# A change to a kernel

A Trainium2 kernel in Tile for eight cores. Each change is traced through the code before it is run; then its result is given, and at the end why.

## The inputs

From the reference program:

~~~python
kernel_name = 'mk_adj_ffn_d1_adj_r2_748388'
~~~

The reference program's inputs, by name, type and shape, before any split over the cores:

~~~text
x: bfloat16 [128, 128, 384]
adj: bfloat16 [128, 128, 128]
L0_gnn_Wl: bfloat16 [2, 384, 384]
L0_gnn_bl: bfloat16 [2, 384]
L0_gnn_Ws: bfloat16 [2, 384, 384]
L0_gnn_bs: bfloat16 [2, 384]
L0_gnn_Wr: bfloat16 [2, 384, 384]
L0_gnn_br: bfloat16 [2, 384]
L0_gnn_ln_w: bfloat16 [2, 384]
L0_gnn_ln_b: bfloat16 [2, 384]
L0_ffn_enc_w: bfloat16 [384, 64]
L0_ffn_enc_b: bfloat16 [64]
L0_ffn_sw_w: bfloat16 [64, 8]
L0_ffn_sw_b: bfloat16 [8]
L0_ffn_w1: bfloat16 [8, 384, 64]
L0_ffn_b1: bfloat16 [8, 64]
L0_ffn_w2: bfloat16 [8, 64, 384]
L0_ffn_b2: bfloat16 [8, 384]
~~~

## The kernel

This version passes the check below.

~~~python
import concourse.bass as bass
import concourse.tile as tile
from concourse import mybir
from concourse.masks import make_identity
A = mybir.ActivationFunctionType
Op = mybir.AluOpType
F32 = mybir.dt.float32
BF = mybir.dt.bfloat16
X = mybir.AxisListType.X
P = 128
D = 384
KC = 3
GPC = 16
NP = GPC // 2
E = 8
R = 64
S_U = float(D) ** -0.5
BIG = 1.0e30
HS = 386
COL = 2.0**-15
S_SQ = 1e-6 / COL
S_LN = 1.0 / (D * S_SQ * S_SQ)
def input_shard_spec():
    ax = ("core_a", "core_b", "hbm")
    return {"x": (ax, None, None), "adj": (ax, None, None)}
def kernel(tc, ins, outs):
    nc = tc.nc
    V, G, S, T = nc.vector, nc.gpsimd, nc.scalar, nc.tensor
    out = outs[0]
    from contextlib import ExitStack
    with ExitStack() as es:
        cst = es.enter_context(tc.sbuf_pool(name="cst", bufs=1))
        wk = es.enter_context(tc.sbuf_pool(name="wk", bufs=4))
        sm = es.enter_context(tc.sbuf_pool(name="sm", bufs=8))
        ps_w = es.enter_context(tc.psum_pool(name="psw", bufs=2))
        ps_c = es.enter_context(tc.psum_pool(name="psc", bufs=3))
        ps_u = es.enter_context(tc.psum_pool(name="psu", bufs=1))
        ps_t = es.enter_context(tc.psum_pool(name="pst", bufs=2))
        every = [nc.dram_tensor(f"every{i}", [8, P, 2 * D], BF) for i in range(NP)]
        cc = es.enter_context(
            tc.collective(replica_groups=[list(range(8))], shared_outs=[t[:] for t in every], sems=NP)
        )
        LN_EXP = "natural_log_exp_and_others"
        S.preload_act_table_set(LN_EXP)
        ident = cst.tile([P, P], BF, name="ident")
        make_identity(nc, ident[:])
        ones = cst.tile([P, P], BF, name="ones")
        V.memset(ones[:], 1.0)
        xin = ins["x"].rearrange("g n d -> n g d")
        adjin = ins["adj"].rearrange("g n m -> n g m")
        xt = {}
        at = {}
        def load_pair(p):
            xt[p] = cst.tile([P, 2, D], BF, name=f"x{p}")
            at[p] = cst.tile([P, 2, P], BF, name=f"a{p}")
            nc.sync.dma_start(out=xt[p][:], in_=xin[:, 2 * p : 2 * p + 2, :])
            nc.sync.dma_start(out=at[p][:], in_=adjin[:, 2 * p : 2 * p + 2, :])
        wraw = {}
        WN = ["L0_gnn_Wl", "L0_gnn_Wr", "L0_gnn_Ws"]
        BN = ["L0_gnn_bl", "L0_gnn_br", "L0_gnn_bs"]
        load_pair(0)
        def load_w(l, eng):
            for m in range(3):
                t = wk.tile([P, KC, D], BF, name=f"wraw{m}", bufs=1)
                eng.dma_start(out=t[:], in_=ins[WN[m]][l].rearrange("(c p) k -> p c k", p=P))
                wraw[(l, m)] = t
        load_w(0, nc.scalar)
        bias = cst.tile([P, 2, 3, HS], BF, name="bias")
        gb = cst.tile([P, 2, D], BF, name="gb")
        for l in range(2):
            for m in range(3):
                nc.sync.dma_start(out=bias[:, l, m, :D], in_=ins[BN[m]][l : l + 1, :].to_broadcast([P, D]))
        for p in range(1, NP):
            load_pair(p)
        nc.sync.dma_start(out=gb[:, 0, :], in_=ins["L0_gnn_ln_w"][1:2, :].to_broadcast([P, D]))
        nc.sync.dma_start(out=gb[:, 1, :], in_=ins["L0_gnn_ln_b"][1:2, :].to_broadcast([P, D]))
        load_w(1, nc.scalar)
        mask = cst.tile([P, 3, P], BF, name="mask")
        V.memset(mask[:, 0:2, :], 1.0)
        G.affine_select(out=mask[:, 0, :], in_=mask[:, 0, :], compare_op=Op.is_gt, fill=0.0, base=0,
                        pattern=[[-1, P]], channel_multiplier=1)
        G.affine_select(out=mask[:, 1, :], in_=mask[:, 1, :], compare_op=Op.is_gt, fill=0.0, base=0,
                        pattern=[[1, P]], channel_multiplier=-1)
        V.tensor_copy(mask[:, 2, :], ident[:])
        epst = cst.tile([P, 1], F32, name="epst")
        V.memset(epst[:], 1e-5)
        zc = cst.tile([P, 2], BF, name="zc")
        zf = cst.tile([P, 2], F32, name="zf")
        V.memset(zf[:], 1e-10 * COL)
        V.tensor_copy(zc[:, 0:1], zf[:, 0:1])
        V.tensor_copy(zf[:, 1:2], zc[:, 0:1])
        V.tensor_tensor(zf[:, 0:1], zf[:, 0:1], zf[:, 1:2], Op.subtract)
        V.tensor_copy(zc[:, 1:2], zf[:, 0:1])
        gbt = cst.tile([P, 2, KC], BF, name="gbt")
        nc.sync.dma_start(out=gbt[:, 0, :], in_=ins["L0_gnn_ln_w"][0].rearrange("(k p) -> p k", p=P))
        nc.sync.dma_start(out=gbt[:, 1, :], in_=ins["L0_gnn_ln_b"][0].rearrange("(k p) -> p k", p=P))
        gbf = cst.tile([P, 2, KC], F32, name="gbf")
        V.tensor_copy(gbf[:], gbt[:])
        NHW = 8
        hw = [cst.tile([P, 3, HS], BF, name=f"hw{i}") for i in range(NHW)]
        for t in hw:
            V.memset(t[:, :, D:HS], COL)
        bsum = cst.tile([P, 6], F32, name="bsum")
        V.reduce_sum(bsum[:], bias[:, :, :, :D].rearrange("p l m d -> p (l m) d"), X)
        V.tensor_scalar(bsum[:], bsum[:], 1.0 / D, None, Op.mult)
        for l in range(2):
            for m in range(3):
                V.tensor_scalar(bias[:, l, m, :D], bias[:, l, m, :D], bsum[:, l * 3 + m : l * 3 + m + 1], None,
                                Op.subtract)
        WT = {}
        def prep_w(l):
            for m in range(3):
                wt = cst.tile([P, KC, D], BF, name=f"wt{l}{m}")
                WT[(l, m)] = wt
                ws = sm.tile([P, KC], F32, name="wsum")
                raw = wraw[(l, m)]
                for k in range(KC):
                    tp = ps_t.tile([P, 2 * D], BF, name="tp")
                    for c in range(KC):
                        T.transpose(tp[:, c * P : (c + 1) * P], raw[:, c, k * P : (k + 1) * P], ident[:])
                    S.activation(wt[:, k, :], tp[:, :D], A.Copy, accum_out=ws[:, k : k + 1])
                V.tensor_scalar(ws[:], ws[:], 1.0 / D, None, Op.mult)
                for k in range(KC):
                    V.tensor_scalar(wt[:, k, :], wt[:, k, :], ws[:, k : k + 1], None, Op.subtract)
        w1 = cst.tile([P, KC, E * R], BF, name="w1")
        w2 = cst.tile([P, 4, D], BF, name="w2")
        b2 = cst.tile([P, D], BF, name="b2")
        mb = cst.tile([P, E, R], BF, name="mb")
        wr = cst.tile([P, KC, E], BF, name="wr")
        br = cst.tile([P, E], F32, name="br")
        desc = cst.tile([P, 4, E], F32, name="desc")
        ohp = [cst.tile([P, 4, P], BF, name=f"ohp{i}") for i in range(2)]
        oht = [cst.tile([P, 4 * P], BF, name=f"oht{i}") for i in range(2)]
        def prep_ffn():
            for k in range(KC):
                nc.scalar.dma_start(
                    out=w1[:, k, :].rearrange("p (e r) -> p e r", e=E),
                    in_=ins["L0_ffn_w1"][:, k * P : (k + 1) * P, :].rearrange("e p r -> p e r"),
                )
            nc.scalar.dma_start(
                out=w2[:], in_=ins["L0_ffn_w2"].rearrange("e r h -> (e r) h").rearrange("(c p) h -> p c h", p=P)
            )
            V.memset(b2[:], 0.0)
            nc.scalar.dma_start(out=b2[0:E, :], in_=ins["L0_ffn_b2"][:, :])
            V.memset(mb[:], 0.0)
            b1t = cst.tile([E, R], BF, name="b1t")
            nc.scalar.dma_start(out=b1t[:], in_=ins["L0_ffn_b1"][:, :])
            V.tensor_copy(mb[0:E], b1t[:, None, :].to_broadcast([E, E, R]))
            G.affine_select(out=mb[0:E], in_=mb[0:E], compare_op=Op.is_equal, fill=-BIG, base=0,
                            pattern=[[-1, E], [0, R]], channel_multiplier=1)
            ew = cst.tile([P, KC, P], BF, name="ew")
            V.memset(ew[:], 0.0)
            nc.scalar.dma_start(out=ew[:, :, :R], in_=ins["L0_ffn_enc_w"].rearrange("(c p) r -> p c r", p=P))
            swp = cst.tile([P, E], BF, name="swp")
            V.memset(swp[:], 0.0)
            nc.scalar.dma_start(out=swp[0:R, :], in_=ins["L0_ffn_sw_w"][:, :])
            ebc = cst.tile([P, P], BF, name="ebc")
            V.memset(ebc[:], 0.0)
            ebr = cst.tile([R, 1], BF, name="ebr")
            nc.scalar.dma_start(out=ebr[:], in_=ins["L0_ffn_enc_b"].rearrange("(r o) -> r o", o=1))
            V.tensor_copy(ebc[0:R, :], ebr[:].to_broadcast([R, P]))
            sbb = cst.tile([P, E], BF, name="sbb")
            nc.scalar.dma_start(out=sbb[:], in_=ins["L0_ffn_sw_b"].rearrange("(o e) -> o e", o=1).to_broadcast([P, E]))
            tp = ps_t.tile([P, 2 * D], BF, name="tp")
            for k in range(KC):
                T.transpose(tp[:, k * P : (k + 1) * P], ew[:, k, :], ident[:])
            ewt = cst.tile([P, KC, P], BF, name="ewt")
            V.tensor_copy(ewt[:].rearrange("p k r -> p (k r)"), tp[:, :D])
            rp = ps_c.tile([P, 512], F32, name="ctx")
            for k in range(KC):
                T.matmul(rp[:, k * E : (k + 1) * E], ewt[:, k, :], swp[:], start=True, stop=True)
            T.matmul(rp[:, 3 * E : 4 * E], ebc[:], swp[:], start=True, stop=True)
            V.tensor_copy(wr[:].rearrange("p k e -> p (k e)"), rp[:, : 3 * E])
            V.tensor_tensor(br[:], rp[:, 3 * E : 4 * E], sbb[:], Op.add)
            G.iota(desc[:], pattern=[[0, 4], [-1, E]], base=E, channel_multiplier=0,
                   allow_small_or_imprecise_dtypes=True)
            for i in range(2):
                G.memset(ohp[i][:], 0.0)
                G.memset(oht[i][:], 0.0)
        def rsqrt(dst, src, scale, bias):
            t = sm.tile([P, 2], F32, name="ln")
            if bias is None:
                S.activation(t[:], src, A.Ln, scale=scale)
            else:
                S.activation(t[:], src, A.Ln, scale=scale, bias=bias)
            S.activation(dst, t[:], A.Exp, scale=-0.5)
        def layernorm(src, dst):
            st = sm.tile([P, 2, 6], F32, name="st")
            mv = sm.tile([P, 2, 2], F32, name="mv")
            rs = sm.tile([P, 2], F32, name="rs")
            for g in range(2):
                V.bn_stats(st[:, g, :], src[:, g, :])
                V.bn_aggr(mv[:, g, :], st[:, g, :])
            rsqrt(rs[:], mv[:, :, 1], 1.0, epst[:])
            for g in range(2):
                V.tensor_scalar(dst[:, g, :], src[:, g, :], mv[:, g, 0:1], rs[:, g : g + 1], Op.subtract, Op.mult)
        def transposed(src, dst_ap):
            tp = ps_t.tile([P, 2 * D], BF, name="tp")
            for k in range(KC):
                for g in range(2):
                    T.transpose(tp[:, (2 * k + g) * P : (2 * k + g + 1) * P], src[:, g, k * P : (k + 1) * P], ident[:])
            S.activation(dst_ap, tp[:].rearrange("p (k g i) -> p k g i", k=KC, g=2), A.Copy)
        def adj_prep(p):
            tp = ps_t.tile([P, 2 * D], BF, name="tp")
            for g in range(2):
                T.transpose(tp[:, g * P : (g + 1) * P], at[p][:, g, :], ident[:])
            ajt = wk.tile([P, 2, P], BF, name="ajt")
            S.activation(ajt[:].rearrange("p g i -> p (g i)"), tp[:, : 2 * P], A.Copy)
            am = wk.tile([P, 2, 3, P], BF, name="am")
            for g in range(2):
                G.tensor_tensor(am[:, g], ajt[:, g, None, :].to_broadcast([P, 3, P]), mask[:], Op.mult)
            return am
        def chain_after(mm, first):
            tc.add_manual_dep(mm.ins, first.ins.name,
                              mybir.DependencyInfo(mybir.DependencyClass.NoSync, mybir.DependencyReason.DATA),
                              reason="bank clear first")
        def gnn_layer(p, l, hT, am, res):
            up = ps_u.tile([P, 512], F32, name="up")
            first = None
            for g in range(2):
                for k in range(KC):
                    mm = T.matmul(up[:, g * P : (g + 1) * P], hT[:, k, g, :], hT[:, k, g, :],
                                  start=(g == 0 and k == 0), stop=False, skip_group_check=True)
                    if first is None:
                        first = mm
                    else:
                        chain_after(mm, first)
            mx = sm.tile([P, 2], F32, name="mx")
            V.reduce_max(mx[:], up[:, : 2 * P].rearrange("p (g i) -> p g i", g=2), X)
            nd = wk.tile([P, 2, P], BF, name="nd")
            for g in range(2):
                V.tensor_scalar(nd[:, g, :], ident[:], mx[:, g : g + 1], -1.0, Op.mult, Op.mult)
            yield
            hts = []
            def project(g):
                ht = hw[(2 * (2 * p + l) + g) % NHW]
                hts.append(ht)
                for m in range(3):
                    wp = ps_w.tile([P, 512], F32, name="wp")
                    for k in range(KC):
                        T.matmul(wp[:, :D], hT[:, k, g, :], WT[(l, m)][:, k, :], start=(k == 0), stop=(k == KC - 1))
                    if (m + g) % 2 == 0:
                        S.activation(ht[:, m, :D], wp[:, :D], A.Copy)
                        G.tensor_tensor(ht[:, m, :D], ht[:, m, :D], bias[:, l, m, :D], Op.add)
                    else:
                        V.tensor_tensor(ht[:, m, :D], wp[:, :D], bias[:, l, m, :D], Op.add)
            project(0)
            T.matmul(up[:, : 2 * P], ones[:], nd[:].rearrange("p g i -> p (g i)"), start=False, stop=True,
                     skip_group_check=True)
            et = wk.tile([P, 2, P], BF, name="et")
            S.activation(et[:].rearrange("p g i -> p (g i)"), up[:, : 2 * P], A.Exp, scale=S_U)
            pt = wk.tile([P, 2, 3, P], BF, name="pt")
            for g in range(2):
                V.tensor_tensor(pt[:, g], et[:, g, None, :].to_broadcast([P, 3, P]), am[:, g], Op.mult)
            yield
            project(1)
            yield
            ssq = sm.tile([P, 2], F32, name="ssq")
            ctxs = []
            for g in range(2):
                cx = ps_c.tile([P, 512], F32, name="ctx")
                ctxs.append(cx)
                mm0 = T.matmul(cx[:, : D + 1], pt[:, g, 0, :], hts[g][:, 0, : D + 1], start=True, stop=False,
                               skip_group_check=True)
                for z in range(2):
                    chain_after(T.matmul(cx[:, D : D + 1], et[:, g, :], zc[:, z : z + 1], start=False, stop=False,
                                         skip_group_check=True), mm0)
                for m in (1, 2):
                    chain_after(T.matmul(cx[:, : D + 1], pt[:, g, m, :], hts[g][:, m, : D + 1], start=False,
                                         stop=(m == 2), skip_group_check=True), mm0)
                sq = wk.tile([P, HS], BF, name="sq")
                S.activation(sq[:, : D + 1], cx[:, : D + 1], A.Square, scale=S_SQ, accum_out=ssq[:, g : g + 1])
            rs = sm.tile([P, 2], F32, name="rs2")
            rsqrt(rs[:], ssq[:], S_LN, None)
            if l == 0:
                cs = wk.tile([P, 2, D], BF, name="cs")
                dg = wk.tile([P, 2, P], BF, name="dg")
                for g in range(2):
                    S.activation(cs[:, g, :], ctxs[g][:, :D], A.Copy)
                for g in range(2):
                    V.tensor_scalar(dg[:, g, :], ident[:], rs[:, g : g + 1], None, Op.mult)
                yield
                hT2 = wk.tile([P, KC, 2, P], BF, name="hT")
                for ks in ((0, 1), (2,)):
                    tp = ps_t.tile([P, 512], F32, name="tp")
                    for k in ks:
                        for g in range(2):
                            o = (k % 2) * 2 * P + g * P
                            T.matmul(tp[:, o : o + P], cs[:, g, k * P : (k + 1) * P], dg[:, g, :], start=True,
                                     stop=True)
                    for k in ks:
                        o = (k % 2) * 2 * P
                        S.activation(hT2[:, k].rearrange("p g i -> p (g i)"), tp[:, o : o + 2 * P], A.Relu,
                                     scale=gbf[:, 0, k : k + 1], bias=gbf[:, 1, k : k + 1])
                res.append(hT2)
            else:
                q = wk.tile([P, 2, D], BF, name="q")
                for g in range(2):
                    V.scalar_tensor_tensor(q[:, g, :], ctxs[g][:, :D], rs[:, g : g + 1], gb[:, 0, :], Op.mult, Op.mult)
                V.tensor_tensor(q[:], q[:], gb[:, 1, None, :].to_broadcast([P, 2, D]), Op.add)
                V.tensor_scalar(q[:], q[:], 0.0, None, Op.max)
                res.append(q)
            yield
        xnT = {}
        x1s = {}
        def pair(p):
            xn = wk.tile([P, 2, D], BF, name="xn")
            layernorm(xt[p], xn)
            hT = wk.tile([P, KC, 2, P], BF, name="hT")
            transposed(xn, hT[:])
            am = adj_prep(p)
            yield
            res = []
            yield from gnn_layer(p, 0, hT, am, res)
            yield from gnn_layer(p, 1, res[0], am, res)
            q = res[1]
            x1 = wk.tile([P, 2, D], BF, name="x1", bufs=6)
            G.tensor_tensor(x1[:], q[:], xt[p][:], Op.add)
            x1s[p] = x1
            xm = wk.tile([P, 2, D], BF, name="xm")
            layernorm(x1, xm)
            yield
            for gi, ps in enumerate(GROUPS):
                if p in ps:
                    if p == ps[0]:
                        xnT[gi] = wk.tile([P, KC, 4, P], BF, name="xT", bufs=2)
                    o = 2 * ps.index(p)
                    transposed(xm, xnT[gi][:, :, o : o + 2, :])
                    yield
                    if p == ps[-1]:
                        yield from ffn(gi)
        def ffn(gi):
            ps = GROUPS[gi]
            NT = 2 * len(ps)
            W = NT * P
            xT = xnT[gi]
            lp = ps_u.tile([P, 512], F32, name="up")
            for t in range(NT):
                for k in range(KC):
                    T.matmul(lp[:, t * E : (t + 1) * E], xT[:, k, t, :], wr[:, k, :], start=(k == 0), stop=(k == 2))
            lg = sm.tile([P, 4, E], F32, name="lg")[:, :NT]
            V.tensor_tensor(lg, lp[:, : NT * E].rearrange("p (t e) -> p t e", t=NT),
                            br[:, None, :].to_broadcast([P, NT, E]), Op.add)
            mx = sm.tile([P, 4], F32, name="rmx")[:, :NT]
            V.reduce_max(mx, lg, X)
            V.tensor_tensor(lg, lg, mx[:, :, None].to_broadcast([P, NT, E]), Op.subtract)
            ex = sm.tile([P, 4, E], F32, name="ex")[:, :NT]
            S.activation(ex, lg, A.Exp)
            pm = sm.tile([P, 4], F32, name="pm")
            V.reduce_sum(pm[:, :NT], ex, X)
            V.reciprocal(pm[:, :NT], pm[:, :NT])
            cd = sm.tile([P, 4, E], F32, name="cd")[:, :NT]
            V.scalar_tensor_tensor(cd, lg, 0.0, desc[:, :NT], Op.is_ge, Op.mult)
            V.reduce_max(mx, cd, X)
            oh = ohp[gi % 2]
            V.tensor_tensor(oh[:, :NT, :E], cd, mx[:, :, None].to_broadcast([P, NT, E]), Op.is_equal)
            yield
            tp = ps_t.tile([P, 2 * D], BF, name="tp")
            for t in range(NT):
                T.transpose(tp[:, t * P : (t + 1) * P], oh[:, t, :], ident[:])
            ot = oht[gi % 2]
            V.tensor_copy(ot[0:E, :W], tp[0:E, :W])
            yield
            gt = wk.tile([P, 4, 4 * P], BF, name="gt", bufs=2)
            for c in range(4):
                hp = ps_w.tile([P, 512], F32, name="wp")
                for k in range(KC):
                    T.matmul(hp[:, :W], w1[:, k, c * P : (c + 1) * P], xT[:, k, :NT].rearrange("p t i -> p (t i)"),
                             start=(k == 0), stop=False)
                T.matmul(hp[:, :W], mb[:, 2 * c : 2 * c + 2, :].rearrange("p e r -> p (e r)"), ot[:, :W], start=False,
                         stop=True)
                S.activation(gt[:, c, :W], hp[:, :W], A.Gelu)
            S.preload_act_table_set(LN_EXP)
            yield
            for h, p in enumerate(ps):
                res = wk.tile([P, 2, D], BF, name="res", bufs=3)
                for g in range(2):
                    t = 2 * h + g
                    op = ps_c.tile([P, 512], F32, name="ctx")
                    for c in range(4):
                        T.matmul(op[:, :D], gt[:, c, t * P : (t + 1) * P], w2[:, c, :], start=(c == 0), stop=False)
                    T.matmul(op[:, :D], ot[:, t * P : (t + 1) * P], b2[:], start=False, stop=True)
                    V.scalar_tensor_tensor(res[:, g, :], op[:, :D], pm[:, t : t + 1], x1s[p][:, g, :], Op.mult, Op.add)
                inc = cc.remote_dma_broadcast_einops(
                    every[p][:], res[:].rearrange("p g d -> p (g d)"), remote_sem=cc.sems[p], repeat="R p f -> S R p f"
                )
                cc.wait_inc(cc.sems[p], inc, acquire=[every[p][:]])
                ov = out.rearrange("(r s g) n d -> s n r g d", r=8, g=2)
                for g in range(2):
                    nc.sync.dma_start(out=ov[p, :, :, g, :].rearrange("n r d -> r n d"),
                                      in_=every[p][:, :, g * D : (g + 1) * D])
                yield
        GROUPS = [(0, 1), (2, 3), (4, 5), (6,), (7,)]
        prep_w(0)
        INFLIGHT = 3
        LAG = 5
        live = []
        todo = list(range(NP))
        since = LAG
        first_prep = True
        step = 0
        while live or todo:
            if todo and len(live) < INFLIGHT and since >= LAG:
                live.append(pair(todo.pop(0)))
                since = 0
            for g in list(live):
                try:
                    next(g)
                except StopIteration:
                    live.remove(g)
            since += 1
            step += 1
            if step == 3:
                prep_w(1)
            if step == 5:
                prep_ffn()
~~~

## The check

Each version is built for the chip and then run in the instruction-level simulator with its race detector on. The run must end, and the outputs must be finite and agree with the reference within bounds. A version can fail by a data race, a semaphore race, a deadlock, NaN or inf, wrong values, a read of memory that it has not written, or a refusal by the build. The simulator fills memory that was never written with NaN and refuses most reads of bytes that still belong to an earlier tile. Tile gives a tile its slot at its first write; tiles of one tag take their slots in the order in which the code first writes them, while other ready work may be reordered; a deadlock over slots is found when the kernel is built. The race detector takes semaphore waits and drains, with what follows from them, as order. Queue order serves between TensorE's matmuls and transposes, except in the row-tile case below; on another engine it does not order a compute instruction's write after an earlier compute instruction's read, whatever the distance. It also counts as data races, when nothing orders them, two engines on one PSUM bank and 32-partition quadrant, reads included; two matmuls from different row tiles of one tiling mode into one bank and quadrant; and two Pool instructions in which different Q7 cores both read or both write the same 16 partitions, the cores being counted from each operand's start partition. A wait on an engine's compute instruction covers its earlier compute instructions. Most reads of SBUF or PSUM bytes last written under another tensor's name are refused, padding included.

## Change 1, to the kernel above

~~~diff
--- before.py
+++ after.py
@@ -34,8 +34,7 @@
         sm = es.enter_context(tc.sbuf_pool(name="sm", bufs=8))
         ps_w = es.enter_context(tc.psum_pool(name="psw", bufs=2))
         ps_c = es.enter_context(tc.psum_pool(name="psc", bufs=3))
-        ps_u = es.enter_context(tc.psum_pool(name="psu", bufs=1))
-        ps_t = es.enter_context(tc.psum_pool(name="pst", bufs=2))
+        ps_t = es.enter_context(tc.psum_pool(name="pst", bufs=3))
         every = [nc.dram_tensor(f"every{i}", [8, P, 2 * D], BF) for i in range(NP)]
         cc = es.enter_context(
             tc.collective(replica_groups=[list(range(8))], shared_outs=[t[:] for t in every], sems=NP)
@@ -184,13 +183,15 @@
             else:
                 S.activation(t[:], src, A.Ln, scale=scale, bias=bias)
             S.activation(dst, t[:], A.Exp, scale=-0.5)
-        def layernorm(src, dst):
+        def ln_stats(src):
             st = sm.tile([P, 2, 6], F32, name="st")
             mv = sm.tile([P, 2, 2], F32, name="mv")
-            rs = sm.tile([P, 2], F32, name="rs")
             for g in range(2):
                 V.bn_stats(st[:, g, :], src[:, g, :])
                 V.bn_aggr(mv[:, g, :], st[:, g, :])
+            return mv
+        def ln_apply(src, dst, mv):
+            rs = sm.tile([P, 2], F32, name="rs")
             rsqrt(rs[:], mv[:, :, 1], 1.0, epst[:])
             for g in range(2):
                 V.tensor_scalar(dst[:, g, :], src[:, g, :], mv[:, g, 0:1], rs[:, g : g + 1], Op.subtract, Op.mult)
@@ -214,8 +215,11 @@
             tc.add_manual_dep(mm.ins, first.ins.name,
                               mybir.DependencyInfo(mybir.DependencyClass.NoSync, mybir.DependencyReason.DATA),
                               reason="bank clear first")
+        held = {"tp": 0, "ctx": 0}
+        free_hw = list(hw)
         def gnn_layer(p, l, hT, am, res):
-            up = ps_u.tile([P, 512], F32, name="up")
+            held["tp"] += 1
+            up = ps_t.tile([P, 512], F32, name="tp")
             first = None
             for g in range(2):
                 for k in range(KC):
@@ -230,11 +234,10 @@
             nd = wk.tile([P, 2, P], BF, name="nd")
             for g in range(2):
                 V.tensor_scalar(nd[:, g, :], ident[:], mx[:, g : g + 1], -1.0, Op.mult, Op.mult)
-            yield
-            hts = []
+            yield (0.42, 1.1, "hw")
+            hts = [free_hw.pop(0) for _ in range(2)]
             def project(g):
-                ht = hw[(2 * (2 * p + l) + g) % NHW]
-                hts.append(ht)
+                ht = hts[g]
                 for m in range(3):
                     wp = ps_w.tile([P, 512], F32, name="wp")
                     for k in range(KC):
@@ -244,19 +247,22 @@
                         G.tensor_tensor(ht[:, m, :D], ht[:, m, :D], bias[:, l, m, :D], Op.add)
                     else:
                         V.tensor_tensor(ht[:, m, :D], wp[:, :D], bias[:, l, m, :D], Op.add)
-            project(0)
             T.matmul(up[:, : 2 * P], ones[:], nd[:].rearrange("p g i -> p (g i)"), start=False, stop=True,
                      skip_group_check=True)
             et = wk.tile([P, 2, P], BF, name="et")
             S.activation(et[:].rearrange("p g i -> p (g i)"), up[:, : 2 * P], A.Exp, scale=S_U)
+            held["tp"] -= 1
+            project(0)
+            yield (2.0, 0.0, "")
             pt = wk.tile([P, 2, 3, P], BF, name="pt")
             for g in range(2):
                 V.tensor_tensor(pt[:, g], et[:, g, None, :].to_broadcast([P, 3, P]), am[:, g], Op.mult)
-            yield
             project(1)
-            yield
+            yield (1.8, 1.2, "ctx1" if l == 0 else "ctx2")
             ssq = sm.tile([P, 2], F32, name="ssq")
             ctxs = []
+            if l == 0:
+                cs = wk.tile([P, 2, D], BF, name="cs")
             for g in range(2):
                 cx = ps_c.tile([P, 512], F32, name="ctx")
                 ctxs.append(cx)
@@ -270,16 +276,16 @@
                                          stop=(m == 2), skip_group_check=True), mm0)
                 sq = wk.tile([P, HS], BF, name="sq")
                 S.activation(sq[:, : D + 1], cx[:, : D + 1], A.Square, scale=S_SQ, accum_out=ssq[:, g : g + 1])
+                if l == 0:
+                    S.activation(cs[:, g, :], cx[:, :D], A.Copy)
+            free_hw.extend(hts)
             rs = sm.tile([P, 2], F32, name="rs2")
             rsqrt(rs[:], ssq[:], S_LN, None)
             if l == 0:
-                cs = wk.tile([P, 2, D], BF, name="cs")
+                yield (1.3, 1.4, "")
                 dg = wk.tile([P, 2, P], BF, name="dg")
                 for g in range(2):
-                    S.activation(cs[:, g, :], ctxs[g][:, :D], A.Copy)
-                for g in range(2):
                     V.tensor_scalar(dg[:, g, :], ident[:], rs[:, g : g + 1], None, Op.mult)
-                yield
                 hT2 = wk.tile([P, KC, 2, P], BF, name="hT")
                 for ks in ((0, 1), (2,)):
                     tp = ps_t.tile([P, 512], F32, name="tp")
@@ -293,23 +299,30 @@
                         S.activation(hT2[:, k].rearrange("p g i -> p (g i)"), tp[:, o : o + 2 * P], A.Relu,
                                      scale=gbf[:, 0, k : k + 1], bias=gbf[:, 1, k : k + 1])
                 res.append(hT2)
+                yield (0.5, 1.3, "tp")
             else:
+                held["ctx"] += 2
+                yield (1.3, 0.9, "")
                 q = wk.tile([P, 2, D], BF, name="q")
                 for g in range(2):
                     V.scalar_tensor_tensor(q[:, g, :], ctxs[g][:, :D], rs[:, g : g + 1], gb[:, 0, :], Op.mult, Op.mult)
+                held["ctx"] -= 2
                 V.tensor_tensor(q[:], q[:], gb[:, 1, None, :].to_broadcast([P, 2, D]), Op.add)
                 V.tensor_scalar(q[:], q[:], 0.0, None, Op.max)
                 res.append(q)
-            yield
+                yield (0.0, 2.2, "")
         xnT = {}
         x1s = {}
         def pair(p):
             xn = wk.tile([P, 2, D], BF, name="xn")
-            layernorm(xt[p], xn)
+            mv = ln_stats(xt[p])
+            am = adj_prep(p)
+            yield (0.2, 1.2, "")
+            ln_apply(xt[p], xn, mv)
+            yield (0.0, 1.2, "")
             hT = wk.tile([P, KC, 2, P], BF, name="hT")
             transposed(xn, hT[:])
-            am = adj_prep(p)
-            yield
+            yield (0.4, 1.0, "tp")
             res = []
             yield from gnn_layer(p, 0, hT, am, res)
             yield from gnn_layer(p, 1, res[0], am, res)
@@ -317,16 +330,19 @@
             x1 = wk.tile([P, 2, D], BF, name="x1", bufs=6)
             G.tensor_tensor(x1[:], q[:], xt[p][:], Op.add)
             x1s[p] = x1
+            yield (0.0, 1.8, "")
             xm = wk.tile([P, 2, D], BF, name="xm")
-            layernorm(x1, xm)
-            yield
+            mv = ln_stats(x1)
+            yield (0.0, 1.2, "")
+            ln_apply(x1, xm, mv)
+            yield (0.0, 1.2, "")
             for gi, ps in enumerate(GROUPS):
                 if p in ps:
                     if p == ps[0]:
                         xnT[gi] = wk.tile([P, KC, 4, P], BF, name="xT", bufs=2)
                     o = 2 * ps.index(p)
                     transposed(xm, xnT[gi][:, :, o : o + 2, :])
-                    yield
+                    yield (0.4, 1.0, "")
                     if p == ps[-1]:
                         yield from ffn(gi)
         def ffn(gi):
@@ -334,7 +350,7 @@
             NT = 2 * len(ps)
             W = NT * P
             xT = xnT[gi]
-            lp = ps_u.tile([P, 512], F32, name="up")
+            lp = ps_t.tile([P, 512], F32, name="tp")
             for t in range(NT):
                 for k in range(KC):
                     T.matmul(lp[:, t * E : (t + 1) * E], xT[:, k, t, :], wr[:, k, :], start=(k == 0), stop=(k == 2))
@@ -344,23 +360,24 @@
             mx = sm.tile([P, 4], F32, name="rmx")[:, :NT]
             V.reduce_max(mx, lg, X)
             V.tensor_tensor(lg, lg, mx[:, :, None].to_broadcast([P, NT, E]), Op.subtract)
+            yield (0.3, 0.7, "")
             ex = sm.tile([P, 4, E], F32, name="ex")[:, :NT]
             S.activation(ex, lg, A.Exp)
-            pm = sm.tile([P, 4], F32, name="pm")
-            V.reduce_sum(pm[:, :NT], ex, X)
-            V.reciprocal(pm[:, :NT], pm[:, :NT])
             cd = sm.tile([P, 4, E], F32, name="cd")[:, :NT]
             V.scalar_tensor_tensor(cd, lg, 0.0, desc[:, :NT], Op.is_ge, Op.mult)
             V.reduce_max(mx, cd, X)
             oh = ohp[gi % 2]
             V.tensor_tensor(oh[:, :NT, :E], cd, mx[:, :, None].to_broadcast([P, NT, E]), Op.is_equal)
-            yield
+            yield (0.0, 0.6, "")
             tp = ps_t.tile([P, 2 * D], BF, name="tp")
             for t in range(NT):
                 T.transpose(tp[:, t * P : (t + 1) * P], oh[:, t, :], ident[:])
             ot = oht[gi % 2]
             V.tensor_copy(ot[0:E, :W], tp[0:E, :W])
-            yield
+            pm = sm.tile([P, 4], F32, name="pm")
+            V.reduce_sum(pm[:, :NT], ex, X)
+            V.reciprocal(pm[:, :NT], pm[:, :NT])
+            yield (0.3, 0.6, "")
             gt = wk.tile([P, 4, 4 * P], BF, name="gt", bufs=2)
             for c in range(4):
                 hp = ps_w.tile([P, 512], F32, name="wp")
@@ -371,7 +388,7 @@
                          stop=True)
                 S.activation(gt[:, c, :W], hp[:, :W], A.Gelu)
             S.preload_act_table_set(LN_EXP)
-            yield
+            yield (1.05 * NT, 0.7, "ctx1")
             for h, p in enumerate(ps):
                 res = wk.tile([P, 2, D], BF, name="res", bufs=3)
                 for g in range(2):
@@ -381,6 +398,7 @@
                         T.matmul(op[:, :D], gt[:, c, t * P : (t + 1) * P], w2[:, c, :], start=(c == 0), stop=False)
                     T.matmul(op[:, :D], ot[:, t * P : (t + 1) * P], b2[:], start=False, stop=True)
                     V.scalar_tensor_tensor(res[:, g, :], op[:, :D], pm[:, t : t + 1], x1s[p][:, g, :], Op.mult, Op.add)
+                yield (2.0, 0.0 if p != ps[-1] else 0.8, "ctx1")
                 inc = cc.remote_dma_broadcast_einops(
                     every[p][:], res[:].rearrange("p g d -> p (g d)"), remote_sem=cc.sems[p], repeat="R p f -> S R p f"
                 )
@@ -389,28 +407,38 @@
                 for g in range(2):
                     nc.sync.dma_start(out=ov[p, :, :, g, :].rearrange("n r d -> r n d"),
                                       in_=every[p][:, :, g * D : (g + 1) * D])
-                yield
         GROUPS = [(0, 1), (2, 3), (4, 5), (6,), (7,)]
-        prep_w(0)
-        INFLIGHT = 3
-        LAG = 5
-        live = []
-        todo = list(range(NP))
-        since = LAG
-        first_prep = True
-        step = 0
-        while live or todo:
-            if todo and len(live) < INFLIGHT and since >= LAG:
-                live.append(pair(todo.pop(0)))
-                since = 0
-            for g in list(live):
+        INFLIGHT = 4
+        def admissible(need):
+            if need == "hw":
+                return len(free_hw) >= 2
+            if need == "tp":
+                return held["tp"] < 2
+            if need == "ctx1":
+                return held["ctx"] <= 2
+            if need == "ctx2":
+                return held["ctx"] == 0
+            return True
+        def emit_all():
+            todo = list(range(NP))
+            live = []
+            now = 0.0
+            while live or todo:
+                while todo and len(live) < INFLIGHT:
+                    live.append([pair(todo.pop(0)), now, ""])
+                ok = [e for e in live if admissible(e[2])]
+                ready = [e for e in ok if e[1] <= now]
+                e = ready[0] if ready else min(ok, key=lambda e: e[1])
+                now = max(now, e[1])
                 try:
-                    next(g)
+                    pe, lat, need = next(e[0])
+                    now += pe
+                    e[1], e[2] = now + lat, need
                 except StopIteration:
-                    live.remove(g)
-            since += 1
-            step += 1
-            if step == 3:
-                prep_w(1)
-            if step == 5:
-                prep_ffn()
+                    live.remove(e)
+        ET = mybir.EngineType
+        with tc.manual_schedule(engines={ET.Activation, ET.PE, ET.DVE, ET.Pool}):
+            prep_w(0)
+            prep_w(1)
+            prep_ffn()
+            emit_all()
~~~

### Trace

1. The diff in order.
 - Pools: `psu` (1 bank) goes; `pst` grows from 2 to 3.
 - `layernorm` is split into `ln_stats` and `ln_apply`; `mv` lives across a yield.
 - `held` and `free_hw` appear; `up` becomes tag `tp`.
 - `hts` come from `free_hw`; the `ones` matmul and the Exp move before `project(0)`; `pt` moves after a yield.
 - `cs` copies move into the ctx loop; layer 1 holds two `ctx` tiles across a yield.
 - `pair` gets more yields; `adj_prep` moves up.
 - ffn: `lp` takes tag `tp`; `pm` is computed later; a yield now stands between `res` and its broadcast.
 - The driver becomes a virtual-time picker with `INFLIGHT = 4`, inside `tc.manual_schedule` over four engines, with `prep_w(1)` and `prep_ffn()` first.

2. PSUM space: 2 (`wp`) + 3 (`ctx`) + 3 (`tp`) = 8 banks. The largest `tp` is 512 F32 = 2048 B, and the BF form is 768 × 2 = 1536 B. The Trainium skill gives 8 banks of 2 KiB per partition, so the sum fits exactly.

3. With four engines in emission order, does any tile's first write need a slot whose last reader is emitted later? Tag `tp`, 3 slots: `held["tp"] += 1` runs at the start of `gnn_layer`, and both entries to it sit behind a yield with need `"tp"`, requiring `held["tp"] < 2`. So at most two `up` tiles are open. The third slot serves `transposed`, `adj_prep`, `hT2`, `lp` and the one-hot transpose. Each of these is filled and drained within one step: `lp` by `V.tensor_tensor(lg, lp...)`, the two `hT2` tiles each by Relu before the next is written. The `up` slot is last read by the Exp, emitted before `held["tp"] -= 1`. No cycle on this tag.

4. Tag `ctx`, 3 slots. Layer 0 enters with `"ctx1"`, `held["ctx"] <= 2`; with two held, one slot is left. Its g = 0 tile is written, squared and copied to `cs` before g = 1 first writes, so one slot suffices. Layer 1 enters with `"ctx2"`, requiring 0 held, then holds 2 until `q`. The ffn's `op` tiles are drained by `scalar_tensor_tensor` in the same step. `rp` in `prep_ffn` precedes all of them. Since `held["ctx"]` is only 0 or 2, three slots always cover the demand.

5. Can `ok` be empty, making `min` fail? Holders of `up` wait with need `"hw"`; there are 8 tiles in `free_hw`, two per pair and at most 4 live pairs, so two are always left for a pair asking. A holder of `ctx` waits with need `""`. Some entry is therefore always admissible.

6. SBUF tags with 4 slots and 4 live pairs: `am`, `et`, `pt`, `cs`, `dg`, `q`, `xn`, `xm` have at most one open tile per pair. `hT`: `hT2` is first written after `project(1)` has read the old one, so one per pair also. `mv`, `rs2`, `lg`, `ex`, `pm` have 8 slots. `res`, 3 slots, is now held across a yield, one per running ffn; ffns belong to pairs 1, 3, 5, 6, 7, and any four consecutive live pairs contain at most three of them.

7. `xT` has 2 slots and the groups are (0,1), (2,3), (4,5), (6), (7). Pair 7 needs group 2's or group 3's slot back, which comes after a Gelu step. Per pair the yields sum to about 12.5 of PE time and 19 of latency, and `ready[0]` prefers the oldest live pair. Pair 0 ends near 41; pair 2 ends near 59 and pair 1 with its ffn (about 9 of PE) near 66; pair 3, with ffn, near 92. So pair 7 starts about 15 or more after pair 5 and ranks below it. From pair 5's transpose to its Gelu step is about 4. The slot returns in time on this estimate.

8. Same question for `oht[gi % 2]`: groups 2 and 4 share `oht[0]`. If pair 7 emitted `V.tensor_copy(ot...)` before pair 5's last `b2` matmul on the columns that the copy writes, values would be wrong. After its copy pair 5 needs about 0.9 + 4.9 + 2.0 + a last step, around 8 to 10, and takes precedence when ready. Pair 7's lag exceeds that by the estimate of step 7. `x1` (6 slots) would overflow only if pair 4 finished before pair 1's ffn did; pair 4 starts after pair 0 ends, whereas pair 1 is then near its ffn.

9. `xnT[gi]` is created by `p == ps[0]`; a partner arriving first would raise a KeyError. Lower pairs rank first and start no later, so pair 0 precedes 1, and 2 precedes 3. Pair 4 starts well before 5.

10. `wraw{m}` has one slot: `load_w(1, nc.scalar)` waits for `prep_w(0)`'s transposes, and `prep_w(0)` drains its PSUM with ACT. If the load were pinned ahead of those copies on the ACT queue, a cycle would follow. The load is written before the `with tc.manual_schedule` block, so it is not among the instructions the block fixes; it can be placed once the slot frees. How the block treats earlier instructions is not printed, so this remains a risk, not a finding.

11. Accumulation in `up`: the first matmul has `start=True`, the rest are chained after it by `chain_after`, and the `ones` matmul accumulates after `nd`. The bank may carry earlier `lp` bits, but `first_mm` clears the bank's bits in the quadrants written, as the Trainium skill says, and all 128 partitions are written. Reads cover `up[:, : 2 * P]`, all written.

12. Moved reads: Exp reads `up` after the `ones` matmul; `pt` reads `et` and `am`, both written; `cs` reads `cx` after `stop`; `pm` reads `ex` after its Exp, and `lg` is not changed in between. `res` is complete before the yield and read by the broadcast afterwards. `free_hw.extend(hts)` comes after the last ctx matmul is emitted, so a later writer of the same `hw` tile is tracked as write after read. Engines are unchanged, and Pool touches no PSUM. `S.preload_act_table_set(LN_EXP)` still follows the Gelu loop.

13. No failure is established. The riskiest item is slot cycles under a fixed order, closed for `tp` and `ctx` by `held["tp"] < 2` and `held["ctx"] == 0`; the ACT-queue load of `wraw` is the residue. The forecast is a pass, with deadlock the main alternative.

Verdict before the run: it passes the check (chance of passing: 71 in 100).

### Result

The version passed the check.

## Why change 1 passed

A near version deadlocked:

~~~text
concourse.bass_interp.DeadlockException: Deadlock detected!
Tile ctx_701 (needed by I-702, InstMatmult from kernel.py::264) is waiting for a slot of tag 'ctx' (without tag= or offset=, a tile's tag is its name) of pool 'psc' (bufs=3); all of that tag's slots are held by ctx_672, ctx_680, ctx_693.
If the tiles on a line above must be live at the same time, raise bufs= for their tag or give some of them another tag.
Core 0, ins I-703, InstMatmult from kernel.py::267 deadlocked waiting for instruction I-702, InstMatmult from kernel.py::264 to start in instruction I-703
[cut]
~~~

From that version to this one (the hunks that bear on the fault; 9 others are left out):

~~~diff
--- before.py
+++ after.py
@@ -216,5 +216,8 @@
                               mybir.DependencyInfo(mybir.DependencyClass.NoSync, mybir.DependencyReason.DATA),
                               reason="bank clear first")
+        held = {"tp": 0, "ctx": 0}
+        free_hw = list(hw)
         def gnn_layer(p, l, hT, am, res):
+            held["tp"] += 1
             up = ps_t.tile([P, 512], F32, name="tp")
             first = None
@@ -250,13 +252,16 @@
             et = wk.tile([P, 2, P], BF, name="et")
             S.activation(et[:].rearrange("p g i -> p (g i)"), up[:, : 2 * P], A.Exp, scale=S_U)
+            held["tp"] -= 1
             project(0)
-            yield
+            yield (2.0, 0.0, "")
             pt = wk.tile([P, 2, 3, P], BF, name="pt")
             for g in range(2):
                 V.tensor_tensor(pt[:, g], et[:, g, None, :].to_broadcast([P, 3, P]), am[:, g], Op.mult)
             project(1)
-            yield
+            yield (1.8, 1.2, "ctx1" if l == 0 else "ctx2")
             ssq = sm.tile([P, 2], F32, name="ssq")
             ctxs = []
+            if l == 0:
+                cs = wk.tile([P, 2, D], BF, name="cs")
             for g in range(2):
                 cx = ps_c.tile([P, 512], F32, name="ctx")
@@ -272,12 +277,12 @@
                 sq = wk.tile([P, HS], BF, name="sq")
                 S.activation(sq[:, : D + 1], cx[:, : D + 1], A.Square, scale=S_SQ, accum_out=ssq[:, g : g + 1])
+                if l == 0:
+                    S.activation(cs[:, g, :], cx[:, :D], A.Copy)
+            free_hw.extend(hts)
             rs = sm.tile([P, 2], F32, name="rs2")
             rsqrt(rs[:], ssq[:], S_LN, None)
             if l == 0:
-                cs = wk.tile([P, 2, D], BF, name="cs")
+                yield (1.3, 1.4, "")
                 dg = wk.tile([P, 2, P], BF, name="dg")
-                for g in range(2):
-                    S.activation(cs[:, g, :], ctxs[g][:, :D], A.Copy)
-                yield
                 for g in range(2):
                     V.tensor_scalar(dg[:, g, :], ident[:], rs[:, g : g + 1], None, Op.mult)
@@ -295,13 +300,16 @@
                                      scale=gbf[:, 0, k : k + 1], bias=gbf[:, 1, k : k + 1])
                 res.append(hT2)
+                yield (0.5, 1.3, "tp")
             else:
-                yield
+                held["ctx"] += 2
+                yield (1.3, 0.9, "")
                 q = wk.tile([P, 2, D], BF, name="q")
                 for g in range(2):
                     V.scalar_tensor_tensor(q[:, g, :], ctxs[g][:, :D], rs[:, g : g + 1], gb[:, 0, :], Op.mult, Op.mult)
+                held["ctx"] -= 2
                 V.tensor_tensor(q[:], q[:], gb[:, 1, None, :].to_broadcast([P, 2, D]), Op.add)
                 V.tensor_scalar(q[:], q[:], 0.0, None, Op.max)
                 res.append(q)
-            yield
+                yield (0.0, 2.2, "")
         xnT = {}
         x1s = {}
@@ -401,29 +408,37 @@
                     nc.sync.dma_start(out=ov[p, :, :, g, :].rearrange("n r d -> r n d"),
                                       in_=every[p][:, :, g * D : (g + 1) * D])
-                yield
         GROUPS = [(0, 1), (2, 3), (4, 5), (6,), (7,)]
+        INFLIGHT = 4
+        def admissible(need):
+            if need == "hw":
+                return len(free_hw) >= 2
+            if need == "tp":
+                return held["tp"] < 2
+            if need == "ctx1":
+                return held["ctx"] <= 2
+            if need == "ctx2":
+                return held["ctx"] == 0
+            return True
+        def emit_all():
+            todo = list(range(NP))
+            live = []
+            now = 0.0
+            while live or todo:
+                while todo and len(live) < INFLIGHT:
+                    live.append([pair(todo.pop(0)), now, ""])
+                ok = [e for e in live if admissible(e[2])]
+                ready = [e for e in ok if e[1] <= now]
+                e = ready[0] if ready else min(ok, key=lambda e: e[1])
+                now = max(now, e[1])
+                try:
+                    pe, lat, need = next(e[0])
+                    now += pe
+                    e[1], e[2] = now + lat, need
+                except StopIteration:
+                    live.remove(e)
         ET = mybir.EngineType
         with tc.manual_schedule(engines={ET.Activation, ET.PE, ET.DVE, ET.Pool}):
             prep_w(0)
-            INFLIGHT = 3
-            LAG = 5
-            live = []
-            todo = list(range(NP))
-            since = LAG
-            first_prep = True
-            step = 0
-            while live or todo:
-                if todo and len(live) < INFLIGHT and since >= LAG:
-                    live.append(pair(todo.pop(0)))
-                    since = 0
-                for g in list(live):
-                    try:
-                        next(g)
-                    except StopIteration:
-                        live.remove(g)
-                since += 1
-                step += 1
-                if step == 3:
-                    prep_w(1)
-                if step == 5:
-                    prep_ffn()
+            prep_w(1)
+            prep_ffn()
+            emit_all()
~~~

The tightest place is tag `ctx`: `bufs=3`, while a layer-1 step leaves two tiles open over a yield until `V.scalar_tensor_tensor(q[:, g, :], ...)` reads them. PE, ACT, DVE and Pool follow emission order, so a tile must not need a slot whose last reader is emitted later and depends on that tile's write or on work behind it.

`return held["ctx"] == 0` keeps a second layer 1 out meanwhile. Layer 0 may enter on the one slot left, because `S.activation(cs[:, g, :], cx[:, :D], A.Copy)` now stands inside the `g` loop and drains each tile before the next is written. The ffn's `op` tiles are drained one by one too.

The near version lacked both: a round-robin driver without `held`, and `cs` copies after both tiles. Its message has `ctx_701` wanting a slot held by `ctx_672`, `ctx_680` and `ctx_693`. By the hunk headers, its line 264 is the first matmul into `cx` and line 267 a chained one behind it. Tiles and instructions are numbered in one count, and one pass of the `g` loop takes 8 numbers, so 672 and 680 are one step's two tiles and 693 and 701 another's. The 13 numbers from 680 to 693 leave no room for the `cs` and `dg` tiles, so the first two are a layer 1's held pair: demand 4 against 3. The reads that would free a slot, by DVE for `q` or by ACT for `cs`, are emitted after the matmul for 701, and the PE work behind that matmul waits for it to start. That all three slots are held is from the message; that the block holds four engines to emission order is read from its name and arguments. The build finds the cycle, so nothing reaches a chip.

The trace in hindsight. The forecast was right. Step 4 decided it, with step 3 doing the same for `tp`. Recounted: 8 banks, 12.54 of PE and 19.0 of latency per pair, 3.9 from pair 5's transpose to its Gelu step.

Step 6 assumes that the live pairs stay consecutive; no printed line enforces that for `res`. The trace does not count `gt`, which has `bufs=2` and is also held over yields. Steps 7 and 8 rest on estimated times and test only the last reuse: `oht` is also shared by groups 0 and 2 and by 1 and 3, and `xT` is reused by groups 2 and 3.

Step 10 left a guess about instructions emitted before the `manual_schedule` block. The pass settles these doubts for this emission order only; other yield times are not run.

To carry over. When engines are held to emission order and a tile stays open across a yield, count per tag the tiles still unread plus those the next step opens at once, against `bufs`, for every step the driver can pick.
